# A change to a kernel

A Trainium2 kernel in raw Bass for eight cores. Each change is traced through the code before it is run; then its result is given, and at the end why.

## The inputs

From the reference program:

~~~python
kernel_name = 'mk_conv_preact_d2_conv_nchw96_61ad1a'
~~~

The reference program's inputs, by name, type and shape, before any split over the cores:

~~~text
x: float32 [2, 96, 96, 96]
L0_conv_W_in: float32 [96, 384]
L0_conv_b_in: float32 [384]
L0_conv_w_dw: float32 [192, 1, 3, 3]
L0_conv_b_dw: float32 [192]
L0_conv_A_log: float32 [768, 16]
L0_conv_Dp: float32 [768]
L0_conv_W_x: float32 [768, 38]
L0_conv_W_delta: float32 [6, 768]
L0_conv_b_delta: float32 [768]
L0_conv_ln_g: float32 [192]
L0_conv_ln_b: float32 [192]
L0_conv_W_out: float32 [192, 96]
L1_conv_xw: float32 [256, 96]
L1_conv_xb: float32 [256]
L1_conv_bcw: float32 [512, 96]
L1_conv_bcb: float32 [512]
L1_conv_dw: float32 [256, 96]
L1_conv_db: float32 [256]
L1_conv_yw: float32 [256, 256]
L1_conv_yb: float32 [256]
L1_conv_mw: float32 [256, 1024]
L1_conv_mb: float32 [256]
L1_conv_gw: float32 [256, 1024]
L1_conv_gb: float32 [256]
L1_conv_ow: float32 [96, 256]
L1_conv_ob: float32 [96]
~~~

## The kernel

This version passes the check below. Parts that the changes do not touch are left out, as marked.

~~~python
from contextlib import ExitStack
import concourse.bass as bass
from concourse import mybir
F32, F32R = mybir.dt.float32, mybir.dt.float32r
ALU = mybir.AluOpType
ACT = mybir.ActivationFunctionType
C, H, W = 96, 96, 96
L = H * W
D = 192
N = 16
EPS = 1e-5
BATCHES, CORES = 2, 8
QUARTERS = CORES // BATCHES
R4 = 4 * W
NR = L // R4
HH = H // 2
PW = W + 2
XR = 5
XB = (HH + 2) // XR
Z_EARLY = 3
SET_AT = {NR // 2 - 5: 0, NR // 2 - 2: 1}
T = 512
# ... lines 23 to 48 stand in the diff
DIRS = (0, 2, 1, 3)
SW = 2 * R4
NS = L // SW
HRING, CRING = 6, 2
LQ = L // QUARTERS
PIECES = 6
TM = LQ // PIECES
YRING = 3
K_ID, K_REV, K_GM, K_MEAN, K_EPS, K_ONE = 0, 128, 256, 256 + C, 384 + C, 385 + C
K_END = K_ONE + 1
ARENA = 48000
ENGINES = 5
def vmamba_then_s6(nc, x, win, wdw, wdv, v192, wxp, alog, dp, wdel, wout, w1, b1, yw, yb, wt, bm, ow, ob, const, inner,
                   pick, out):
    ctx = ExitStack()
    with ctx:
        def sb(name, shape):
            return ctx.enter_context(nc.sbuf_tensor(name, shape, F32))
        def sem(name):
            return ctx.enter_context(nc.semaphore(name))
        u_d = nc.dram_tensor("u_d", [D, L], F32).ap()
        bc_d = nc.dram_tensor("bc_d", [2, N, T], F32).ap()
        z_d = nc.dram_tensor("z_d", [D, L], F32).ap()
        yf_d = nc.dram_tensor("yf_d", [D, L], F32).ap()
        yb_d = nc.dram_tensor("yb_d", [D, L], F32).ap()
# ... lines 74 to 76 left out
        cst = sb("cst", [128, K_END])
        ident = cst[:, K_ID:K_ID + 128]
        flip = cst[:, K_REV:K_REV + 128]
# ... lines 80 to 84 left out
        wz = sb("wz", [C, D])
        wzs = sb("wzs", [C, D])
        bzs = sb("bzs", [128, 2])
        taps = sb("taps", [128, 2, 9])
        vec = sb("vec", [128, 8])
        wx = sb("wx", [128, 2, 3, XC])
        wdl = sb("wdl", [97, KT * 128])
        aneg = sb("aneg", [128, N * KT])
# ... lines 93 to 99 stand in the diff
        gn = sb("gn", [C, 8])
        b1t = sb("b1t", [128, 8])
        b1s = sb("b1s", [128, 8])
        nb1 = sb("nb1", [128, 2])
        zero = sb("zero", [128, 1])
        ybt = sb("ybt", [128, 2])
        bmt = sb("bmt", [128, 4])
        bmf = sb("bmf", [128, 4])
        owt = sb("owt", [128, 2, C])
        obt = sb("obt", [C, 1])
        arena = sb("arena", [128, ARENA])
        arena_at = nc.sbuf_base - 4 * ARENA
        def lay(at, sizes):
            out_ = []
            for n in sizes:
                out_.append(arena[:, at:at + n])
                at += n
            assert at <= ARENA, at
            return out_
# ... lines 119 to 131 left out
        (p_mf,) = lay(ARENA - 8 * 512, [8 * 512])
# ... lines 133 to 135 left out
        step = 6 * PW + 4
        at_rows = ARENA - 8 * 512 - 1904
        at_taps = at_rows + 4 * step
        x_rows_hi = [part_at(f"x_rows_hi_{q}", at_rows + q * step, [C + 1, 6, PW]) for q in range(2)]
# ... lines 140 to 160 stand in the diff
        o_rs = o_rs.rearrange("p (q t) -> p q t", q=2)
        o_sq = o_sq.rearrange("p (q j t) -> p q j t", q=2, j=2)
        o_n = o_n.rearrange("p (q j t) -> p q j t", q=N_RING, j=2)
        o_g, o_z = (v.rearrange("p (q j t) -> p q j t", q=q, j=2) for v, q in ((o_g, G_RING), (o_z, LATE_RING)))
        second, l_0 = lay(0, [2 * L, 2 * L])
# ... lines 166 to 183 left out
        m_g, m_p = (v.rearrange("p (j t) -> p j t", j=2) for v in lay(at_tail, [2 * TM, 2 * TM]))
        at_y_hi, at_y_lo = at_tail + 4 * TM, len(late) * PIECE
        y_hi, y_lo = ([part_at(f"y_{i}_{q}", at + q * 2 * PIECE, [128, 2 * NDIR, TM]) for q in range(2)]
                      for i, at in enumerate((at_y_hi, at_y_lo)))
        assert at_y_hi + 4 * PIECE <= ARENA and at_y_lo + 4 * PIECE <= at_first
        c_weights = l_w[:, 3 * LAT:4 * LAT]
        x_hi, x_lo = (part_at(f"x_{i}", at_first + i * PIECE, [C, NDIR, TM]) for i in range(2))
# ... lines 191 to 197 stand in the diff
        weights_in = sem("weights_in")
        merge_parts_in = [sem(f"merge_parts_in_{half}") for half in range(2)]
        norm_weights_in = sem("norm_weights_in")
        image_in = [sem(f"image_in_{half}") for half in range(2)]
# ... lines 202 to 236 left out
        u_in = [sem(f"u_in_{q}") for q in range(2)]
        u_reversed = sem("u_reversed")
# ... lines 239 to 270 stand in the diff
        post_z_in = [sem(f"post_z_in_{q}") for q in range(LATE_RING)]
        post_ways_sum = sem("post_ways_sum")
# ... lines 273 to 318 left out
        def barrier(eng, index):
            eng.drain().then_inc(phase_done, 1)
            eng.wait_ge(phase_done, ENGINES * (index + 1))
        def wait(eng, semaphore, count):
            if count > 0:
                eng.wait_ge(semaphore, count)
        def is_state(g):
            return 0 <= g < NCH * N
        def piece(step, table):
            for m in (step // N + 1, (step + LEAD) // N + 1):
# ... lines 329 to 339 stand in the diff
        def conv_rows(r):
            return p_xp[:, 4 * r:4 * r + 6, :]
        def backward(v, s):
            return v[:, ::-1][:, s * SW:(s + 1) * SW]
        def columns(v, i, width, back=False):
            at = bass.ds(W - width - i * width if back else i * width, width)
# ... lines 346 to 359 left out
        post = [*range(1, NCH - 1), 0, NCH - 1]
# ... lines 361 to 370 left out
        def _(sp):
# ... lines 372 to 403 left out
            def store_set(set_):
# ... lines 405 to 410 left out
                else:
                    for half in range(2):
                        sp.wait_ge(sets_silu, 3 + half)
                        rows = slice(half * HH // 2, (half + 1) * HH // 2)
# ... lines 415 to 433 left out
            for q in range(2):
                sp.wait_ge(z_stored[q], 32 * NCH // 2)
            barrier(sp, 0)
            def load_u(m):
                wait(sp, du_ready, KT * (m - 1))
                wait(sp, xdbl_psum, m - 1)
                u, fwd, bwd = uu[:, m % 2], bass.ds(m * T, T), bass.ds(L - T - m * T, T)
                for to, of in ((u[:, 0, :], u_d[0:128, fwd]), (u[0:64, 1, :], u_d[128:D, fwd]),
                               (u[:, 2, :], u_d[0:128, bwd]), (u[64:128, 3, :], u_d[128:D, bwd])):
                    sp.dma_start(to, of).then_inc(u_in[m % 2], 16)
            def store_b(m):
# ... lines 445 to 460 stand in the diff
            load_u(1)
            store_b(0)
            for c in range(NCH):
                for p in range(N // 2):
                    spread_b(c, p)
                    if p == 0 and c + 2 < NCH:
                        load_u(c + 2)
                if c + 1 < NCH:
# ... lines 469 to 471 left out
            def load_sums(c):
                at, q = bass.ds(post[c] * T, T), in_slot(c)
# ... lines 474 to 485 stand in the diff
            def load_later_sums(c):
                if c:
                    load_sums(c)
            def load_late(c):
                at, late = bass.ds(post[c] * T, T), c % LATE_RING
                wait(sp, post_gated, 2 * (c - LATE_RING + 1))
                sp.dma_start(o_z[:, late, 0, :], z_d[0:128, at]).then_inc(post_z_in[late], 16)
                sp.dma_start(o_z[0:64, late, 1, :], z_d[128:D, at]).then_inc(post_z_in[late], 16)
                sp.dma_start(xr[:, at], x[0, :, at]).then_inc(post_z_in[late], 16)
# ... lines 495 to 515 left out
        def _(pool):
            pool.memset(p_xp, 0.0).then_inc(pads_zeroed, 1)
            pool.wait_ge(taps_high, 1)
            pool.tensor_tensor(taps_lo, p_wa, taps_hi.bitcast(F32), ALU.subtract).then_inc(taps_split, 1)
            for r in range(NR // 2):
                pool.wait_ge(rows_high, r + 1)
                wait(pool, conv_psum, r - 1)
# ... lines 523 to 576 stand in the diff
                for j, n_ in halves:
                    pool.wait_ge(post_scaled, 2 * c + j + 1)
                    norm = o_n[0:n_, c % N_RING, j, :]
                    pool.tensor_tensor(norm, norm, o_z[0:n_, c % LATE_RING, j, :], ALU.mult).then_inc(post_gated, 1)
# ... lines 581 to 588 left out
            def gather(to, rows, column, arrived):
                numbers = bass.IndirectOffsetOnAxis(ap=picked[0:to.shape[0], column:column + 1], axis=0)
                pool.indirect_dma_start(to, None, rows, numbers).then_inc(arrived, 16)
# ... lines 592 to 612 left out
        def _(act):
# ... lines 614 to 630 left out
            def silu_set(set_):
                for half in range(2):
                    act.wait_ge(tap_added, set_ * 18 + 17 + half)
                    rows = p_ac[:, set_, half * HH // 2:(half + 1) * HH // 2, :]
# ... lines 635 to 651 left out
            for r2 in range(NR // 4):
                for q in range(2):
# ... lines 654 to 659 left out
                    act.activation(p_us[:, q, :], bank[q][:, 0:R4], ACT.Silu, bias=vec[:, 6:7]).then_inc(silu_done, 1)
                    if r2 * 2 + q in SET_AT:
                        silu_set(SET_AT[r2 * 2 + q])
            barrier(act, 0)
            def copy_xdbl(m):
# ... lines 665 to 758 stand in the diff
                for j, n_ in halves:
                    act.wait_ge(post_centred, 2 * c + j + 1)
                    act.activation(o_sq[0:n_, c % 2, j, :], o_g[0:n_, c % G_RING, j, :], ACT.Square).then_inc(post_square, 1)
            def one_over_deviation(c):
                act.wait_ge(post_var, c + 1)
                wait(act, post_norm, 2 * (c - 1))
                act.activation(o_rs[:, c % 2, :], bank[2 + c % 2][:, :], ACT.Ln, bias=eps).then_inc(post_ln, 1)
                act.wait_ge(post_ln, c + 1)
                act.activation(o_rs[:, c % 2, :], o_rs[:, c % 2, :], ACT.Exp, scale=-0.5).then_inc(post_rstd, 1)
            def scale_norm(c):
                wait(act, post_out, c - N_RING + 1)
                for j, n_ in halves:
                    act.wait_ge(post_norm, 2 * c + j + 1)
                    act.activation(o_n[0:n_, c % N_RING, j, :], o_g[0:n_, c % G_RING, j, :], ACT.Identity,
                                   bias=vec[0:n_, 4 + j:5 + j], scale=vec[0:n_, 2 + j:3 + j]).then_inc(post_scaled, 1)
# ... lines 774 to 779 left out
            def gates(ct, r):
                i, at = ct * NR + r, slice(r * R4, (r + 1) * R4)
# ... lines 782 to 835 left out
        def _(dve):
# ... lines 837 to 885 left out
            for set_ in range(2):
                dve.wait_ge(projection_copied, XB * (set_ + 1))
                for tap in range(9):
                    for half in range(2):
                        r0, n_ = half * HH // 2, HH // 2
                        rows = p_ac[:, set_, r0:r0 + n_, :]
                        moved = p_x2[:, set_, r0 + tap // 3:r0 + tap // 3 + n_, tap % 3:tap % 3 + W]
                        if tap == 0:
                            dve.tensor_scalar(rows, moved, taps[:, set_, 0:1], None, ALU.mult).then_inc(tap_added, 1)
                        else:
                            dve.wait_ge(tap_added, set_ * 18 + (tap - 1) * 2 + half + 1)
                            dve.scalar_tensor_tensor(rows, moved, taps[:, set_, tap:tap + 1], rows, ALU.mult, ALU.add) \
                                .then_inc(tap_added, 1)
            barrier(dve, 0)
            dve.memset(xd[64:96, :], 0.0)
# ... lines 901 to 979 stand in the diff
                for j, n_ in halves:
                    dve.wait_ge(post_ways_sum, 2 * c + j + 1)
                    dve.scalar_tensor_tensor(o_g[0:n_, c % G_RING, j, :], o_in[0:n_, in_slot(c), 0, j, :], dsum[0:n_, j:j + 1],
                                             o_in[0:n_, in_slot(c), 1, j, :], ALU.mult, ALU.add).then_inc(post_sum, 1)
            def centre(c):
                dve.wait_ge(post_mean, c + 1)
                for j, n_ in halves:
                    g = o_g[0:n_, c % G_RING, j, :]
                    dve.tensor_tensor(g, g, bank[c % 2][0:n_, :], ALU.subtract).then_inc(post_centred, 1)
# ... lines 989 to 1013 left out
            def inputs(ct, r):
                i, at = ct * NR + r, slice(r * R4, (r + 1) * R4)
# ... lines 1016 to 1024 left out
            def scan(ct, d, s):
                n, at = turn_of[ct, d, s], slice(s * SW, (s + 1) * SW)
                before = turn_of[ct, d, s - 1] if s else None
                wait(dve, l1_stored[n % HRING], 16 * (n // HRING))
                wait(dve, l1_scanned, max(n - 1, before + 1 if s else 0))
                start = l_h[:, before % HRING, SW - 1:SW] if s else zero[:, :]
                if d < 2:
                    dve.wait_ge(l1_v, ct * NR + 2 * (s + 1) if d == 0 else (ct + 1) * NR)
                    a, v = ((backward(w, s) if d else w[:, at]) for w in (l_a[ct], l_v[ct]))
                else:
                    c = copy_of[ct, d, s]
                    dve.wait_ge(l1_columns_copied, c + 1)
                    a, v = (l_cp[:, c % CRING, i, ::-1 if d == 3 else 1] for i in ((0, 1) if ct == 0 else (1, 0)))
                dve.tensor_tensor_scan(l_h[:, n % HRING, :], a, v, start, ALU.mult, ALU.add).then_inc(l1_scanned, 1)
# ... lines 1039 to 1101 left out
        def _(pe):
# ... lines 1103 to 1126 left out
            def project_z(c):
                pe.wait_ge(z_bias, 1)
                wait(pe, z_silu, 2 * (c - 1))
                at = slice(c * T, (c + 1) * T)
# ... lines 1131 to 1137 left out
            for i in range(2 * XB):
# ... lines 1139 to 1141 left out
                if i < XB:
                    for half in range(2):
                        at = half * HH + row
                        mm = pe.matmul(bank[2 + i % 2][64 * half:64 * half + 64, 0:XR * PW], p_wi[:, 128:D],
                                       p_xp[:, at:at + XR, :].rearrange("p h w -> p (h w)"), start=True, stop=True)
                else:
                    mm = pe.matmul(bank[2 + i % 2][:, 0:XR * PW], p_wi[:, 0:128],
                                   p_xp[:, HH + row:HH + row + XR, :].rearrange("p h w -> p (h w)"), start=True, stop=True)
                mm.then_inc(projection_psum, 1)
            pe.wait_ge(taps_split, 1)
            pe.wait_ge(merge_bias, 1)
            for r2 in range(NR // 4):
                for q in range(2):
# ... lines 1155 to 1159 left out
                    for tap in range(9):
                        hi, lo = taps_hi[:, tap, :], taps_lo[:, tap, :]
                        xh, xl = (v[q][:, tap // 3:tap // 3 + 4, tap % 3:tap % 3 + W] for v in (x_rows_hi, x_rows_lo))
                        for i, (w, x_) in enumerate(((hi, xh), (hi, xl), (lo, xh))):
# ... lines 1164 to 1267 stand in the diff
                pe.matmul(to, w[0], v[:, 0, :], start=True, stop=False)
                return pe.matmul(to, w[1], v[0:64, 1, :], start=False, stop=True)
            def mean(c):
                pe.wait_ge(post_sum, 2 * (c + 1))
                wait(pe, post_centred, 2 * (c - 1))
                over_channels(bank[c % 2][:, :], ones, o_g[:, c % G_RING]).then_inc(post_mean, 1)
            def variance(c):
                pe.wait_ge(post_square, 2 * (c + 1))
                wait(pe, post_ln, c - 1)
                over_channels(bank[2 + c % 2][:, :], ones, o_sq[:, c % 2]).then_inc(post_var, 1)
            def project_out(c):
                pe.wait_ge(post_gated, 2 * (c + 1))
                wait(pe, x1_ready, c - 1)
                over_channels(bank[4 + c % 2][0:C, :], w_out, o_n[:, c % N_RING]).then_inc(post_out, 1)
# ... lines 1282 to 1285 left out
            def gate_bias():
                for j in range(8):
                    mm = pe.matmul(WB[1][:, j:j + 1], l_w[:, j * 128:(j + 1) * 128], gn[:, 0:1], start=True, stop=True)
# ... lines 1289 to 1353 left out
    order = [g * D + c for g in range(4) for c in range(128)]
    order += [g * D + 128 + c for g in (0, 2, 1, 3) for c in range(64)]
    order = np.array(order)
# ... lines 1357 to 1405 left out
        for piece in range(PIECES):
# ... lines 1407 to 1419 left out
~~~

## The check

Each version is built for the chip and then run in the instruction-level simulator with its race detector on. The run must end, and the outputs must be finite and agree with the reference within bounds. A version can fail by a data race, a semaphore race, a deadlock, NaN or inf, wrong values, a read of memory that it has not written, or a refusal by the build. The simulator fills memory that was never written with NaN and refuses most reads of bytes that still belong to an earlier tile.

## Change 1, to the kernel above

~~~diff
--- before.py
+++ after.py
@@ -23,26 +23,23 @@
 TB = T // 128
 NCH = L // T
 KT = 4 * D // 128
-KD = 4
-ORDER = (4, 5, 0, 1, 2, 3)
+HALF = KT // 2
+PAIRS = KT // 2
 UC = 384
 DTR, B0, C0, XC = 6, 32, 64, 80
 LEAD = 7
-DELTA_AT = {-4: 0, -1: 1, 1: 2, 4: 3, 7: 4, 9: 5}
+DELTA_AT = {2 * k: k for k in range(KT)}
 def later(table, steps):
     return {at + steps: what for at, what in table.items()}
-XDBL_AT, TURN_BC_AT = {-6: 0}, {3: 0}
-ABS_EXP_AT, LOG_AT, REST_AT, DT_AT, DU_AT = (later(DELTA_AT, steps) for steps in (1, 2, 4, 5, 6))
-TURN_AT = {4: 0, 7: 1}
-LAST_AT = 2
-BACK_AT = {6: 0, 9: 1, 11: 2}
+XDBL_AT, TURN_C_AT = {-3: 0}, {-2: 0}
+ABS_EXP_AT, LOG_AT, FINISH_AT, DU_AT = (later(DELTA_AT, steps) for steps in (0, 1, 2, 3))
+Y_OUT_AT = 1
 STEPS = range(-N - LEAD - 1, (NCH + 1) * N)
-EXP_ORDER, SCAN_ORDER = (4, 0, 1, 5, 2, 3), (0, 1, 4, 2, 3, 5)
-EXP_DONE, SCAN_DONE = ({k: order.index(k) + 1 for k in range(KT)} for order in (EXP_ORDER, SCAN_ORDER))
 ADD, SUM, MEAN, CENTRE, SQUARE, VAR, RSTD, NORM, SCALE, GATE, OUT, RESIDUAL = 0, 0, 1, 2, 2, 3, 4, 5, 5, 6, 7, 8
 LATE = GATE - 2
 LAST_LAG = RESIDUAL
 IN_RING, N_RING, G_RING, LATE_RING = 3, 3, 8, 4
+SC_RING = 8
 LAT = 256
 NPASS = LAT // 128
 NDIR = 4
@@ -93,7 +90,7 @@
         dps = sb("dps", [128, 2, 4])
         dsum = sb("dsum", [128, 2])
         carry = sb("carry", [128, N, KT])
-        bct = sb("bct", [128, 2, TB, 2 * N])
+        cct = sb("cct", [128, 3, TB, N])
         wo = sb("wo", [128, 2, C])
         bnst = sb("bnst", [C, NCH * 6])
         mv = sb("mv", [C, 2])
@@ -140,21 +137,15 @@
         x_rows_lo = [part_at(f"x_rows_lo_{q}", at_rows + (2 + q) * step, [C + 1, 6, PW]) for q in range(2)]
         taps_hi, taps_lo = (part_at(f"taps_{i}", at_taps + i * 9 * 128, [C + 1, 9, 128]) for i in range(2))
         assert at_taps + 2 * 9 * 128 <= ARENA
-        (dt, du, dut, duT, dbu, dA, h, bb, dg, sc, yT, uu, xd, ee, ll, qq, ys) = lay(0, [
-            2 * KT * T, 2 * KD * T, 2 * T, 2 * TB * 256, 2 * KD * T, 2 * 2 * T, 2 * KT * T, 4 * T, 2 * T, 2 * UC, 2 * TB * UC,
-            2 * 4 * T, T, 2 * T, 2 * T, 2 * T, 3 * T])
-        dt = dt.rearrange("p (q k t) -> p q k t", q=2, k=KT)
-        du = du.rearrange("p (q k t) -> p q k t", q=2, k=KD)
-        dut = dut.rearrange("p (k t) -> p k t", k=2)
-        duT = duT.rearrange("p (q b d) -> p q b d", q=2, b=TB)
-        dbu = dbu.rearrange("p (q k t) -> p q k t", q=2, k=KD)
-        dA = dA.rearrange("p (q k t) -> p q k t", q=2, k=2)
-        h = h.rearrange("p (q k t) -> p q k t", q=2, k=KT)
+        (dt, du, dbu, h, bb, sc, ee, ww, ll, uu, xd, ys) = lay(0, [
+            2 * KT * T, 2 * KT * T, 2 * KT * T, 2 * KT * T, 4 * T, SC_RING * UC, 2 * T, 2 * T, 2 * T, 2 * 4 * T,
+            T, PAIRS * T])
+        dt, du, dbu, h = (v.rearrange("p (q k t) -> p q k t", q=2, k=KT) for v in (dt, du, dbu, h))
         bb = bb.rearrange("p (q i t) -> p q i t", q=2, i=2)
-        dg, sc, ee, ll, qq = (v.rearrange("p (q t) -> p q t", q=2) for v in (dg, sc, ee, ll, qq))
-        yT = yT.rearrange("p (q b c) -> p q b c", q=2, b=TB)
+        sc = sc.rearrange("p (q c) -> p q c", q=SC_RING)
+        ee, ww, ll = (v.rearrange("p (q t) -> p q t", q=2) for v in (ee, ww, ll))
         uu = uu.rearrange("p (q j t) -> p q j t", q=2, j=4)
-        ys = ys.rearrange("p (k t) -> p k t", k=3)
+        ys = ys.rearrange("p (k t) -> p k t", k=PAIRS)
         (o_g, o_sq, o_rs, o_n, o_z, o_in) = lay(L, [
             G_RING * 2 * T, 4 * T, 2 * T, N_RING * 2 * T, LATE_RING * 2 * T, IN_RING * 6 * T])
         o_in = o_in.rearrange("p (q i j t) -> p q i j t", q=IN_RING, i=3, j=2)
@@ -191,7 +182,7 @@
         c_hi, c_lo = (part_at(f"c_{i}", at_first + 2 * PIECE + i * LAT, [C, LAT]) for i in range(2))
         assert 2 * PIECE + 2 * LAT <= WEIGHTS
         bank = [ctx.enter_context(nc.psum_tensor(f"bank{i}", [128, T], F32)) for i in range(8)]
-        P, DA, DB, Y, DELTA, TURN = bank[0:2], bank[2:4], bank[4], bank[5], bank[6], bank[7]
+        P, DA, Y, MIX = bank[0:2], bank[2:4], bank[4:7], bank[7]
         WB = bank[6:8]
         ZP = (bank[4:6], bank[6:8])
         phase_done = sem("phase_done")
@@ -239,32 +230,25 @@
         xdbl_psum = sem("xdbl_psum")
         xdbl_copied = sem("xdbl_copied")
         B_stored = sem("B_stored")
-        BC_turned_psum = sem("BC_turned_psum")
-        BC_turned = sem("BC_turned")
+        C_turned_psum = sem("C_turned_psum")
+        C_turned = sem("C_turned")
         delta_psum = sem("delta_psum")
         abs_done = sem("abs_done")
         exp_neg_done = sem("exp_neg_done")
+        one_plus_exp = sem("one_plus_exp")
         ln_done = sem("ln_done")
-        rounded_one_plus_exp = sem("rounded_one_plus_exp")
-        log_rest_ready = sem("log_rest_ready")
-        softplus_main = sem("softplus_main")
+        softplus_head = sem("softplus_head")
+        softplus_rest = sem("softplus_rest")
         dt_ready = sem("dt_ready")
         du_ready = sem("du_ready")
-        duT_psum = sem("duT_psum")
-        duT_ready = sem("duT_ready")
         B_spread = [sem(f"B_spread_{q}") for q in range(2)]
-        diag_ready = sem("diag_ready")
-        dBu_by_tensor = sem("dBu_by_tensor")
-        dBu_by_pool = sem("dBu_by_pool")
+        dBu_ready = sem("dBu_ready")
         decay_ready = sem("decay_ready")
         scanned = sem("scanned")
         carry_kept = sem("carry_kept")
         h_turned = sem("h_turned")
-        y_added_by_vector = sem("y_added_by_vector")
-        y_scaled_by_scalar = sem("y_scaled_by_scalar")
-        y_added_by_tensor = sem("y_added_by_tensor")
-        y_last_block_copied = sem("y_last_block_copied")
-        y_turned_back = sem("y_turned_back")
+        y_scaled = sem("y_scaled")
+        y_added = sem("y_added")
         y_copied = sem("y_copied")
         y_stored = sem("y_stored")
         post_in = [sem(f"post_in_{q}") for q in range(IN_RING)]
@@ -329,11 +313,11 @@
                 if 0 <= m < NCH and step - (m - 1) * N in table:
                     return m, table[step - (m - 1) * N]
             return None
-        def back(step):
-            c, n = step // N - 1, step % N
-            return (c, BACK_AT[n]) if 0 <= c < NCH and n in BACK_AT else None
         def delta_bank(m, i):
-            return DA[1] if m == 0 and i % 2 else DELTA
+            return DA[1] if m == 0 and i % 2 else MIX
+        def u_of(m, k):
+            u = uu[:, m % 2]
+            return u[:, 2, ::-1] if k in (2, 3) else u[:, k // 4, :]
         def z_with(r):
             rest = NCH - Z_EARLY
             return range(Z_EARLY + rest * r // (NR // 2), Z_EARLY + rest * (r + 1) // (NR // 2))
@@ -445,16 +429,16 @@
                 sp.wait_ge(xdbl_copied, m + 1)
                 sp.dma_start(bc_d[m % 2], xd[B0:B0 + N, :]).then_inc(B_stored, 16)
             def store_y(c):
-                fwd, bwd = bass.ds(c * T, T), bass.ds(L - T - c * T, T)
-                sp.wait_ge(y_copied, 3 * (c + 1))
-                sp.dma_start(yf_d[0:128, fwd], ys[:, 0, :]).then_inc(y_stored, 16)
-                sp.dma_start(yb_d[0:128, bwd], ys[:, 1, :]).then_inc(y_stored, 16)
-                sp.dma_start(yf_d[128:D, fwd], ys[0:64, 2, :]).then_inc(y_stored, 16)
-                sp.dma_start(yb_d[128:D, bwd], ys[64:128, 2, :]).then_inc(y_stored, 16)
+                at = bass.ds(c * T, T)
+                sp.wait_ge(y_copied, PAIRS * (c + 1))
+                sp.dma_start(yf_d[0:128, at], ys[:, 0, :]).then_inc(y_stored, 16)
+                sp.dma_start(yb_d[0:128, at], ys[:, 1, :]).then_inc(y_stored, 16)
+                sp.dma_start(yf_d[128:D, at], ys[0:64, 2, :]).then_inc(y_stored, 16)
+                sp.dma_start(yb_d[128:D, at], ys[64:128, 2, :]).then_inc(y_stored, 16)
             def spread_b(c, p):
                 pair = c * (N // 2) + p
                 sp.wait_ge(B_stored, 16 * (c + 1))
-                wait(sp, dBu_by_pool, 4 * (pair - 1))
+                wait(sp, dBu_ready, 4 * (pair - 1))
                 sp.dma_start(bb[:, pair % 2, :, :], bc_d[c % 2, p * 2:p * 2 + 2, :].unsqueeze(0).broadcast_to([128, 2, T])) \
                     .then_inc(B_spread[pair % 2], 16)
             load_u(0)
@@ -474,12 +458,13 @@
                 wait(sp, post_sum, 2 * (c - IN_RING + 1))
                 if post[c] in (0, NCH - 1):
                     sp.wait_ge(y_stored, 64 * NCH)
-                for i, of in enumerate((u_d, yf_d, yb_d)):
-                    sp.dma_start(o_in[:, q, i, 0, :], of[0:128, at]).then_inc(post_in[q], 16)
-                    sp.dma_start(o_in[0:64, q, i, 1, :], of[128:D, at]).then_inc(post_in[q], 16)
+                back = bass.ds(L - T - post[c] * T, T)
+                for i, (of, where) in enumerate(((u_d, at), (yf_d, at), (yb_d, back))):
+                    sp.dma_start(o_in[:, q, i, 0, :], of[0:128, where]).then_inc(post_in[q], 16)
+                    sp.dma_start(o_in[0:64, q, i, 1, :], of[128:D, where]).then_inc(post_in[q], 16)
             sp.wait_ge(y_stored, 64 * (NCH - 1))
             sp.wait_ge(du_ready, KT * NCH)
-            sp.wait_ge(BC_turned_psum, NCH)
+            sp.wait_ge(xdbl_psum, NCH)
             load_sums(0)
             store_y(NCH - 1)
             barrier(sp, 1)
@@ -523,54 +508,37 @@
                 pool.tensor_tensor(x_rows_lo[r % 2], conv_rows(r), x_rows_hi[r % 2].bitcast(F32), ALU.subtract) \
                     .then_inc(rows_split, 1)
             barrier(pool, 0)
-            def rest_of_log(m, i):
-                if m == 0:
-                    return
-                pool.wait_ge(rounded_one_plus_exp, KT * m + i + 1)
-                pool.tensor_tensor(qq[:, i % 2, :], ee[:, i % 2, :], qq[:, i % 2, :], ALU.subtract).then_inc(log_rest_ready, 1)
-            def finish_dt(m, i):
-                k, q = ORDER[i], m % 2
-                if m == 0:
-                    return
-                pool.wait_ge(log_rest_ready, KT * m + i + 1)
-                pool.wait_ge(softplus_main, KT * m + i + 1)
-                wait(pool, decay_ready, KT * N * (m - 1))
-                pool.tensor_tensor(dt[:, q, k, :], ll[:, i % 2, :], qq[:, i % 2, :], ALU.add).then_inc(dt_ready, 1)
             def times_u(m, i):
-                k, q = ORDER[i], m % 2
-                u = uu[:, q, 2, ::-1] if k in (2, 3) else uu[:, q, k // KD, :]
                 pool.wait_ge(dt_ready, KT * m + i + 1)
-                if k < KD:
-                    wait(pool, dBu_by_pool, 2 * N * (m - 1))
-                else:
-                    wait(pool, duT_psum, 2 * (m - 1) + k - KD + 1)
-                pool.tensor_tensor(du[:, q, k, :] if k < KD else dut[:, k - KD, :], dt[:, q, k, :], u,
-                                   ALU.mult).then_inc(du_ready, 1)
-            def state(c, n):
-                g, pair = c * N + n, c * (N // 2) + n // 2
-                pool.wait_ge(du_ready, KT * (c + 1))
+                wait(pool, dBu_ready, 2 * N * (m - 1))
+                pool.tensor_tensor(du[:, m % 2, i, :], dt[:, m % 2, i, :], u_of(m, i), ALU.mult).then_inc(du_ready, 1)
+            def keep_carry(g):
+                pool.wait_ge(scanned, KT * (g + 1))
+                pool.tensor_copy(carry[:, g % N, :], h[:, g % 2, :, T - 1]).then_inc(carry_kept, 1)
+            def state(g):
+                c, n = divmod(g, N)
+                pair = g // 2
                 if n % 2 == 0:
                     pool.wait_ge(B_spread[pair % 2], 16 * (pair // 2 + 1))
-                b = bb[:, pair % 2, n % 2, :].unsqueeze(1).broadcast_to([128, 2, T])
+                b = bb[:, pair % 2, n % 2, :].unsqueeze(1).broadcast_to([128, HALF, T])
                 for half in range(2):
-                    ks = slice(2 * half, 2 * half + 2)
-                    wait(pool, scanned, KT * (g - 2) + max(SCAN_DONE[2 * half], SCAN_DONE[2 * half + 1]))
-                    pool.tensor_tensor(dbu[:, g % 2, ks, :], du[:, c % 2, ks, :], b, ALU.mult).then_inc(dBu_by_pool, 1)
+                    ks = slice(half * HALF, (half + 1) * HALF)
+                    pool.wait_ge(du_ready, KT * c + (half + 1) * HALF)
+                    wait(pool, scanned, KT * (g - 2) + (half + 1) * HALF)
+                    pool.tensor_tensor(dbu[:, g % 2, ks, :], du[:, c % 2, ks, :], b, ALU.mult).then_inc(dBu_ready, 1)
             for step in STEPS:
-                if is_state(step):
-                    state(*divmod(step, N))
-                if made := piece(step, DT_AT):
-                    finish_dt(*made)
+                if is_state(step - 1):
+                    keep_carry(step - 1)
+                if is_state(step + 1):
+                    state(step + 1)
                 if made := piece(step, DU_AT):
                     times_u(*made)
-                if made := piece(step, REST_AT):
-                    rest_of_log(*made)
             barrier(pool, 1)
             def add_ways(c):
                 q = in_slot(c)
                 pool.wait_ge(post_in[q], 96 * (c // IN_RING + 1))
                 for j, n_ in halves:
-                    forward, backward_ = o_in[0:n_, q, 1, j, :], o_in[0:n_, q, 2, j, :]
+                    forward, backward_ = o_in[0:n_, q, 1, j, :], o_in[0:n_, q, 2, j, ::-1]
                     pool.tensor_tensor(forward, forward, backward_, ALU.add).then_inc(post_ways_sum, 1)
             def gate(c):
                 pool.wait_ge(post_z_in[c % LATE_RING], 48 * (c // LATE_RING + 1))
@@ -665,94 +633,81 @@
                 act.wait_ge(xdbl_psum, m + 1)
                 wait(act, delta_psum, KT * m)
                 wait(act, B_stored, 16 * m)
-                act.copy(xd[0:XC, :], TURN[0:XC, :]).then_inc(xdbl_copied, 1)
+                act.copy(xd[0:XC, :], MIX[0:XC, :]).then_inc(xdbl_copied, 1)
             def reverse_rest(m):
                 act.wait_ge(u_in[m % 2], 64 * (m // 2 + 1))
                 act.copy(uu[64:128, m % 2, 1, :], uu[64:128, m % 2, 3, ::-1]).then_inc(u_reversed, 1)
-            def copy_bc(m):
-                act.wait_ge(BC_turned_psum, m + 1)
-                wait(act, y_added_by_vector, 3 * N * (m - 1))
-                rows = TURN[:, 0:TB * C].rearrange("p (b i n) -> p b i n", b=TB, i=3)[:, :, B0 // 32:C0 // 32 + 1, 0:N]
-                act.copy(bct[:, m % 2, :, :].rearrange("p b (i n) -> p b i n", i=2), rows).then_inc(BC_turned, 1)
+            def copy_c(m):
+                act.wait_ge(C_turned_psum, m + 1)
+                wait(act, y_scaled, TB * N * (m - 2))
+                turned = MIX[:, 0:TB * C].rearrange("p (b n) -> p b n", b=TB)[:, :, C0:C0 + N]
+                act.copy(cct[:, m % 3, :, :], turned).then_inc(C_turned, 1)
             def abs_of_delta(m, i):
                 item = KT * m + i
                 act.wait_ge(delta_psum, item + 1)
-                wait(act, log_rest_ready, item - 1)
+                wait(act, softplus_head, item - 1)
                 act.activation(ee[:, i % 2, :], delta_bank(m, i)[:, :], ACT.Abs).then_inc(abs_done, 1)
             def exp_of_abs(m, i):
-                item = KT * m + i
-                act.wait_ge(abs_done, item + 1)
+                act.wait_ge(abs_done, KT * m + i + 1)
                 act.activation(ee[:, i % 2, :], ee[:, i % 2, :], ACT.Exp, scale=-1.0).then_inc(exp_neg_done, 1)
-            def log_of_exp(m, i):
+            def add_one(m, i):
                 item = KT * m + i
                 act.wait_ge(exp_neg_done, item + 1)
+                wait(act, softplus_rest, item - 1)
+                act.activation(ww[:, i % 2, :], ee[:, i % 2, :], ACT.Copy, bias=1.0).then_inc(one_plus_exp, 1)
+            def log_of_sum(m, i):
+                item = KT * m + i
+                act.wait_ge(one_plus_exp, item + 1)
                 wait(act, dt_ready, item - 1)
-                act.activation(ll[:, i % 2, :], ee[:, i % 2, :], ACT.Ln, bias=1.0).then_inc(ln_done, 1)
-            def copy_dut(m, i):
-                act.wait_ge(duT_psum, 2 * m + i + 1)
-                wait(act, dBu_by_tensor, 2 * N * (m - 1))
-                act.copy(duT[:, m % 2, :, i * 128:(i + 1) * 128], TURN[:, :].rearrange("p (b d) -> p b d", b=TB)) \
-                    .then_inc(duT_ready, 1)
-            def diagonal(g):
-                c, n = divmod(g, N)
-                act.wait_ge(BC_turned, c + 1)
-                wait(act, dBu_by_tensor, 2 * (g - 1))
-                for b in range(TB):
-                    made = act.activation(dg[:, g % 2, b * 128:(b + 1) * 128], ident, ACT.Copy, scale=bct[:, c % 2, b, n:n + 1])
-                made.then_inc(diag_ready, 1)
+                act.activation(ll[:, i % 2, :], ww[:, i % 2, :], ACT.Ln).then_inc(ln_done, 1)
             def decay(g, k):
                 c, n = divmod(g, N)
-                act.wait_ge(dt_ready, KT * (c + 1))
-                if k < KD:
-                    to = DA[k % 2][:, :]
-                    wait(act, scanned, KT * g + SCAN_DONE[k - 2] if k >= 2 else KT * (g - 1) + SCAN_DONE[k + 2])
-                else:
-                    to = dA[:, g % 2, k - KD, :]
-                    wait(act, scanned, KT * (g - 2) + SCAN_DONE[k])
-                act.activation(to, dt[:, c % 2, k, :], ACT.Exp, scale=aneg[:, n * KT + k:n * KT + k + 1]) \
+                act.wait_ge(dt_ready, KT * c + (KT if g == 0 else k + 1))
+                wait(act, scanned, KT * g + k - 1)
+                act.activation(DA[k % 2][:, :], dt[:, c % 2, k, :], ACT.Exp, scale=aneg[:, n * KT + k:n * KT + k + 1]) \
                     .then_inc(decay_ready, 1)
-            def scale_last_block(g):
+            def scale_block(g, b):
                 c, n = divmod(g, N)
-                act.wait_ge(h_turned, TB * (g + 1))
-                wait(act, y_added_by_tensor, g - 1)
-                act.activation(sc[:, g % 2, :], P[1][:, 0:UC], ACT.Copy, scale=bct[:, c % 2, TB - 1, N + n:N + n + 1]) \
-                    .then_inc(y_scaled_by_scalar, 1)
-            def copy_last_block(c):
-                act.wait_ge(y_added_by_tensor, N * (c + 1))
-                wait(act, y_turned_back, 3 * (c - 1))
-                act.copy(yT[:, c % 2, TB - 1, :], Y[:, 0:UC]).then_inc(y_last_block_copied, 1)
+                use = TB * g + b
+                if n == 0:
+                    act.wait_ge(C_turned, c + 1)
+                act.wait_ge(h_turned, use + 1)
+                wait(act, y_added, use - SC_RING + 1)
+                act.activation(sc[:, use % SC_RING, :], P[b % 2][:, 0:UC], ACT.Copy, scale=cct[:, c % 3, b, n:n + 1]) \
+                    .then_inc(y_scaled, 1)
+            def copy_y(c, pair):
+                act.wait_ge(y_added, TB * N * (c + 1))
+                wait(act, y_stored, 64 * c)
+                act.copy(ys[:, pair, :], Y[pair][:, :]).then_inc(y_copied, 1)
             act.preload_act_table_set("natural_log_exp_and_others")
             act.wait_ge(carry_zeroed, 1)
             for g in STEPS:
-                if is_state(g):
-                    decay(g, 2)
-                if made := piece(g, LOG_AT):
-                    log_of_exp(*made)
+                done = g // N - 1 if g % N == Y_OUT_AT and 0 < g // N <= NCH else None
+                for k in range(2, KT):
+                    if is_state(g):
+                        decay(g, k)
+                    if done is not None and k < 2 + PAIRS:
+                        copy_y(done, k - 2)
+                    if is_state(g - 1):
+                        scale_block(g - 1, k - 2)
+                if made := piece(g + 1, XDBL_AT):
+                    reverse_rest(made[0])
+                if made := piece(g - 1, XDBL_AT):
+                    copy_xdbl(made[0])
+                if made := piece(g - 1, TURN_C_AT):
+                    copy_c(made[0])
+                if is_state(g + 1):
+                    decay(g + 1, 0)
                 if made := piece(g, ABS_EXP_AT):
                     abs_of_delta(*made)
-                if is_state(g):
-                    decay(g, 3)
+                if made := piece(g, LOG_AT):
+                    add_one(*made)
+                if is_state(g + 1):
+                    decay(g + 1, 1)
                 if made := piece(g, ABS_EXP_AT):
                     exp_of_abs(*made)
-                if g % N == LAST_AT and 0 < g // N <= NCH:
-                    copy_last_block(g // N - 1)
-                if made := piece(g - 1, XDBL_AT):
-                    copy_xdbl(made[0])
-                if made := piece(g + 1, XDBL_AT):
-                    reverse_rest(made[0])
-                if made := piece(g - 1, TURN_BC_AT):
-                    copy_bc(made[0])
-                if made := piece(g - 1, TURN_AT):
-                    copy_dut(*made)
-                if is_state(g + 1):
-                    diagonal(g + 1)
-                    decay(g + 1, 4)
-                    decay(g + 1, 0)
-                if is_state(g - 1):
-                    scale_last_block(g - 1)
-                if is_state(g + 1):
-                    decay(g + 1, 1)
-                    decay(g + 1, 5)
+                if made := piece(g, LOG_AT):
+                    log_of_sum(*made)
             barrier(act, 1)
             def square(c):
                 wait(act, post_var, c - 1)
@@ -901,79 +856,47 @@
             dve.memset(xd[96:97, :], 1.0)
             dve.memset(carry[:, :, :], 0.0).then_inc(carry_zeroed, 1)
             dve.wait_ge(carry_zeroed, 1)
-            def round_one_plus_exp(m, i):
+            def head_of_softplus(m, i):
+                dve.wait_ge(exp_neg_done, KT * m + i + 1)
+                delta = delta_bank(m, i)[:, :]
+                dve.scalar_tensor_tensor(delta, delta, 0.0, ee[:, i % 2, :], ALU.max, ALU.add).then_inc(softplus_head, 1)
+            def rest_of_softplus(m, i):
                 item = KT * m + i
-                dve.wait_ge(exp_neg_done, item + 1)
-                wait(dve, dt_ready, item - 1)
-                dve.tensor_scalar(qq[:, i % 2, :], ee[:, i % 2, :], 1.0, -1.0, ALU.add, ALU.add) \
-                    .then_inc(rounded_one_plus_exp, 1)
-            def softplus(m, i):
+                dve.wait_ge(one_plus_exp, item + 1)
+                dve.wait_ge(softplus_head, item + 1)
+                delta = delta_bank(m, i)[:, :]
+                dve.scalar_tensor_tensor(delta, ww[:, i % 2, :], -1.0, delta, ALU.add, ALU.subtract).then_inc(softplus_rest, 1)
+            def finish_softplus(m, i):
                 item = KT * m + i
                 dve.wait_ge(ln_done, item + 1)
-                dve.scalar_tensor_tensor(ll[:, i % 2, :], delta_bank(m, i)[:, :], 0.0, ll[:, i % 2, :], ALU.max, ALU.add) \
-                    .then_inc(softplus_main, 1)
-            def finish_first_dt(i):
-                dve.wait_ge(rounded_one_plus_exp, i + 1)
-                dve.tensor_tensor(qq[:, i % 2, :], ee[:, i % 2, :], qq[:, i % 2, :], ALU.subtract).then_inc(log_rest_ready, 1)
-                dve.wait_ge(log_rest_ready, i + 1)
-                dve.wait_ge(softplus_main, i + 1)
-                dve.tensor_tensor(dt[:, 0, ORDER[i], :], ll[:, i % 2, :], qq[:, i % 2, :], ALU.add).then_inc(dt_ready, 1)
+                dve.wait_ge(softplus_rest, item + 1)
+                wait(dve, decay_ready, KT * N * (m - 1))
+                wait(dve, du_ready, KT * (m - 1))
+                dve.tensor_tensor(dt[:, m % 2, i, :], ll[:, i % 2, :], delta_bank(m, i)[:, :], ALU.subtract) \
+                    .then_inc(dt_ready, 1)
             def scan(g, k):
-                c, n = divmod(g, N)
-                dve.wait_ge(decay_ready, KT * g + EXP_DONE[k])
+                n = g % N
+                dve.wait_ge(decay_ready, KT * g + k + 1)
+                dve.wait_ge(dBu_ready, 2 * g + k // HALF + 1)
                 if k == 0:
                     wait(dve, h_turned, TB * (g - 1))
-                    wait(dve, carry_kept, g - N + 1)
-                if k < KD:
-                    dve.wait_ge(dBu_by_pool, 2 * g + k // 2 + 1)
-                    a, b = DA[k % 2][:, :], dbu[:, g % 2, k, :]
-                else:
-                    dve.wait_ge(dBu_by_tensor, 2 * g + k - KD + 1)
-                    a, b = dA[:, g % 2, k - KD, :], DB[:, :]
-                dve.tensor_tensor_scan(h[:, g % 2, k, :], a, b, carry[:, n, k:k + 1], ALU.mult, ALU.add).then_inc(scanned, 1)
-            def keep_carry(g):
-                dve.wait_ge(scanned, KT * (g + 1))
-                dve.tensor_copy(carry[:, g % N, :], h[:, g % 2, :, T - 1]).then_inc(carry_kept, 1)
-            def add_y(g, b):
-                c, n = divmod(g, N)
-                y, cc = yT[:, c % 2, b, :], bct[:, c % 2, b, N + n:N + n + 1]
-                dve.wait_ge(h_turned, TB * g + b + 1)
-                if n == 0:
-                    wait(dve, y_turned_back, 3 * (c - 1))
-                    dve.tensor_scalar(y, P[b % 2][:, 0:UC], cc, None, ALU.mult).then_inc(y_added_by_vector, 1)
-                else:
-                    dve.wait_ge(y_added_by_vector, 3 * (g - 1) + b + 1)
-                    dve.scalar_tensor_tensor(y, P[b % 2][:, 0:UC], cc, y, ALU.mult, ALU.add).then_inc(y_added_by_vector, 1)
-            def copy_y(c, unit):
-                dve.wait_ge(y_turned_back, 3 * c + unit + 1)
-                wait(dve, y_stored, 64 * c)
-                dve.tensor_copy(ys[:, unit, :], TURN[:, :]).then_inc(y_copied, 1)
+                    wait(dve, carry_kept, g - 1)
+                dve.tensor_tensor_scan(h[:, g % 2, k, :], DA[k % 2][:, :], dbu[:, g % 2, k, :], carry[:, n, k:k + 1],
+                                       ALU.mult, ALU.add).then_inc(scanned, 1)
             for g in STEPS:
                 if is_state(g):
                     scan(g, 0)
+                if made := piece(g, FINISH_AT):
+                    finish_softplus(*made)
+                if is_state(g):
                     scan(g, 1)
-                if is_state(g - 1):
-                    keep_carry(g - 1)
-                    add_y(g - 1, 0)
+                if made := piece(g, LOG_AT):
+                    head_of_softplus(*made)
                 if is_state(g):
-                    scan(g, 4)
-                if is_state(g - 1):
-                    add_y(g - 1, 1)
-                if is_state(g):
-                    scan(g, 2)
+                    for k in range(2, KT):
+                        scan(g, k)
                 if made := piece(g, LOG_AT):
-                    softplus(*made)
-                if is_state(g - 1):
-                    add_y(g - 1, 2)
-                if made := piece(g, LOG_AT):
-                    round_one_plus_exp(*made)
-                    if made[0] == 0:
-                        finish_first_dt(made[1])
-                if made := back(g - 1):
-                    copy_y(*made)
-                if is_state(g):
-                    scan(g, 3)
-                    scan(g, 5)
+                    rest_of_softplus(*made)
             barrier(dve, 1)
             def add_input(c):
                 wait(dve, post_scaled, 2 * (c - G_RING + 1))
@@ -1164,104 +1087,61 @@
                             mm = pe.matmul(bank[q][:, 0:R4], w, x_, start=(tap + i == 0), stop=(tap == 8 and i == 2))
                     mm.then_inc(conv_psum, 1)
             barrier(pe, 0)
-            freed = [(phase_done, ENGINES)]
-            def take_turn_bank(until):
-                pe.wait_ge(*freed[0])
-                freed[0] = until
             def xdbl(m):
-                take_turn_bank((xdbl_copied, m + 1))
+                wait(pe, dt_ready, KT * m)
                 pe.wait_ge(u_reversed, m + 1)
-                o, u = TURN[0:XC, :], uu[:, m % 2]
+                o, u = MIX[0:XC, :], uu[:, m % 2]
                 pe.matmul(o, wx[:, 0, 0, :], u[:, 0, :], start=True, stop=False)
                 pe.matmul(o, wx[:, 0, 1, :], u[:, 1, :], start=False, stop=False)
                 pe.matmul(o, wx[:, 0, 2, :], u[:, 2, ::-1], start=False, stop=True).then_inc(xdbl_psum, 1)
-            def turn_bc(m):
-                take_turn_bank((BC_turned, m + 1))
+            def turn_c(m):
+                pe.wait_ge(xdbl_copied, m + 1)
                 for b in range(TB):
-                    mm = pe.transpose(TURN[:, b * C:(b + 1) * C], xd[0:C, b * 128:(b + 1) * 128], cst[0:C, K_ID:K_ID + C])
-                mm.then_inc(BC_turned_psum, 1)
+                    mm = pe.transpose(MIX[:, b * C:(b + 1) * C], xd[0:C, b * 128:(b + 1) * 128], cst[0:C, K_ID:K_ID + C])
+                mm.then_inc(C_turned_psum, 1)
             def delta(m, i):
-                k = ORDER[i]
-                wait(pe, softplus_main, KT * m + i - (1 if m == 0 else 0))
-                pe.wait_ge(xdbl_copied, m + 1)
-                pe.matmul(delta_bank(m, i)[:, :], wdl[:, k * 128:(k + 1) * 128], xd[0:97, :], start=True, stop=True) \
+                pe.wait_ge(C_turned, m + 1)
+                wait(pe, dt_ready, KT * m + i - (1 if m == 0 else 0))
+                pe.matmul(delta_bank(m, i)[:, :], wdl[:, i * 128:(i + 1) * 128], xd[0:97, :], start=True, stop=True) \
                     .then_inc(delta_psum, 1)
-            def turn_du(m, i):
-                take_turn_bank((duT_ready, 2 * m + i + 1))
-                pe.wait_ge(du_ready, KT * m + i + 1)
-                for b in range(TB):
-                    mm = pe.transpose(TURN[:, b * 128:(b + 1) * 128], dut[:, i, b * 128:(b + 1) * 128], ident)
-                mm.then_inc(duT_psum, 1)
-            def times_b(g, i):
-                c = g // N
-                pe.wait_ge(diag_ready, g + 1)
-                pe.wait_ge(duT_ready, 2 * (c + 1))
-                wait(pe, scanned, KT * g + (SCAN_DONE[KD] if i else 0))
-                for b in range(TB):
-                    mm = pe.matmul(DB[:, b * 128:(b + 1) * 128], duT[:, c % 2, b, i * 128:(i + 1) * 128],
-                                   dg[:, g % 2, b * 128:(b + 1) * 128], start=True, stop=True)
-                mm.then_inc(dBu_by_tensor, 1)
+            def turn(to, of, first):
+                return pe.matmul(to, of, ident, start=first, stop=True, is_transpose=True, skip_group_check=True)
             def turn_h(g, b):
                 pe.wait_ge(scanned, KT * (g + 1))
-                if b == 1:
-                    wait(pe, y_scaled_by_scalar, g)
-                else:
-                    wait(pe, y_added_by_vector, (3 * g, 0, 3 * g + 1, 3 * g + 2)[b])
+                wait(pe, y_scaled, TB * g + b - 1)
                 at = slice(b * 128, (b + 1) * 128)
-                def add(col, k, first=False):
-                    return pe.matmul(P[b % 2][:, col:col + 128], h[:, g % 2, k, at], ident, start=first, stop=True,
-                                     is_transpose=True, skip_group_check=True)
-                add(0, 0, True)
-                add(0, 1)
-                add(128, 2)
-                add(128, 3)
-                add(256, 4)
-                add(256, 5).then_inc(h_turned, 1)
-            def add_last_block(g):
+                for k in range(KT):
+                    to = P[b % 2][:, k // 2 * 128:(k // 2 + 1) * 128]
+                    mm = turn(to, h[:, g % 2, k, at], k == 0)
+                mm.then_inc(h_turned, 1)
+            def add_block(g, b):
                 c, n = divmod(g, N)
-                pe.wait_ge(y_scaled_by_scalar, g + 1)
-                if n == 0:
-                    wait(pe, y_last_block_copied, c)
-                pe.matmul(Y[:, 0:UC], ident, sc[:, g % 2, :], start=(n == 0), stop=(n == N - 1)).then_inc(y_added_by_tensor, 1)
-            def turn_back_y(c, unit):
-                take_turn_bank((y_copied, 3 * c + unit + 1))
-                pe.wait_ge(y_last_block_copied, c + 1)
-                pe.wait_ge(y_added_by_vector, 3 * N * (c + 1))
-                for b in range(TB):
-                    y = yT[:, c % 2, b, unit * 128:(unit + 1) * 128]
-                    there, back_ = slice(b * 128, (b + 1) * 128), slice((TB - 1 - b) * 128, (TB - b) * 128)
-                    if unit == 0:
-                        mm = pe.matmul(TURN[:, there], y, ident, start=True, stop=True)
-                    elif unit == 1:
-                        mm = pe.matmul(TURN[:, back_], y, flip, start=True, stop=True)
-                    else:
-                        pe.matmul(TURN[0:64, there], y[:, 0:64], ident, start=True, stop=True)
-                        mm = pe.matmul(TURN[64:128, back_], y[:, 64:128], flip, start=True, stop=True)
-                mm.then_inc(y_turned_back, 1)
+                use = TB * g + b
+                pe.wait_ge(y_scaled, use + 1)
+                for pair in range(PAIRS):
+                    if n == 0 and b == 0:
+                        wait(pe, y_copied, PAIRS * (c - 1) + pair + 1 if c else 0)
+                    mm = turn(Y[pair][:, b * 128:(b + 1) * 128], sc[:, use % SC_RING, pair * 128:(pair + 1) * 128],
+                              n == 0 and b == 0)
+                mm.then_inc(y_added, 1)
             for g in STEPS:
                 if is_state(g - 1):
                     turn_h(g - 1, 0)
-                if is_state(g):
-                    times_b(g, 0)
+                    turn_h(g - 1, 1)
+                if is_state(g - 2):
+                    add_block(g - 2, 2)
+                    add_block(g - 2, 3)
                 if is_state(g - 1):
-                    turn_h(g - 1, 1)
                     turn_h(g - 1, 2)
-                if is_state(g):
-                    times_b(g, 1)
-                if is_state(g - 1):
+                    add_block(g - 1, 0)
                     turn_h(g - 1, 3)
-                if is_state(g - 2):
-                    add_last_block(g - 2)
-                if made := back(g):
-                    turn_back_y(*made)
+                    add_block(g - 1, 1)
                 if made := piece(g, XDBL_AT):
                     xdbl(made[0])
+                if made := piece(g, TURN_C_AT):
+                    turn_c(made[0])
                 if made := piece(g, DELTA_AT):
                     delta(*made)
-                if made := piece(g, TURN_AT):
-                    turn_du(*made)
-                if made := piece(g, TURN_BC_AT):
-                    turn_bc(made[0])
             barrier(pe, 1)
             ones, w_out = (mean192, mean192[0:64, :]), (wo[:, 0, :], wo[0:64, 1, :])
             def over_channels(to, w, v):
~~~

### Trace

1. Hunks in order.
 - Constants: `ORDER`, `KD` and the scan orders go. `DELTA_AT` becomes 0,2,..,10 and `SC_RING = 8` is new.
 - `bct` becomes `cct` with three slots.
 - The phase-1 arena is laid out anew.
 - Banks become `P`=0-1, `DA`=2-3, `Y`=4-6, `MIX`=7.
 - Semaphores are renamed and added.
 - `u_of` replaces `back`.
 - SP: `store_y` stores yb in scan order, `load_sums` reads it at `back`, and the last wait is on `xdbl_psum`.
 - Pool: keeps the carry, makes all dbu, and reverses yb in `add_ways`.
 - ACT: new softplus steps, all scaling by C, and the y copies.
 - DVE: only scans and softplus.
 - PE: `turn_h`, then `add_block`, which accumulates y in PSUM.

2. Space. KT=6, T=512. Four arrays of 6144 floats end at 24576, bb at 26624, sc at 29696, ee/ww/ll at 32768, uu at 36864, xd at 37376, ys at 38912. ARENA is 48000, so it fits. `cct` holds 192 floats where `bct` held 256.

3. Does `load_sums(0)`, issued before `barrier(sp, 1)`, overwrite live phase-1 data? o_in starts at 9216+18432=27648 with slots of 3072. Slot 0 would hit sc and ee; slot 2 is 33792..36864, wholly inside uu. `in_slot` is left out. In the old layout slots 0 and 1 lay on yT, which the old waits did not cover, while slot 2 lay on uu and the head of xd, matching the old waits. With slot 2, uu's readers are `times_u`, `xdbl` and `reverse_rest`, covered by `du_ready` 108 and `xdbl_psum` 18 (`xdbl` waits `u_reversed`); xd now starts exactly at 36864, so the dropped transpose wait is not needed.

4. Step table. `piece` gives local = step-16(m-1). For chunk 0, xdbl is at -19, the C turn at -18, deltas at -16..-6, finishes at -14..-4 and du at -13..-3. Pool makes state 0 at step -1. For chunk m, the last du is at local 13 and the first state is made at local 15, so each is issued in time.

5. MIX bank. `xdbl(m)` waits `dt_ready` 6m, so every delta of m-1 has been read. `turn_c` waits `xdbl_copied`, `delta` waits `C_turned` m+1 and the previous item's `dt_ready`. Chunk 0 alternates MIX and DA[1] and waits `dt_ready` i-1, which frees the bank used two items back. DA[1] is next written by `decay(0, 1)`, and `KT if g == 0` waits for all six finishes. No two engines meet on a bank here.

6. Softplus. Head is max(δ,0)+e, rest is (w-1)-head, finish is ln w-rest = max(δ,0)+ln w+(e-(w-1)). For e=1e-9, w=1 and the result is e, so the small tail is kept. Each DVE instruction has one tensor input in PSUM. The Trainium skill's PSUM page allows only one, so these are legal. `ACT.Copy` with an immediate bias fits scale·in+bias.

7. Are ee, ww and ll reused too soon? `abs_of_delta` waits `softplus_head` item-1. The other reader of ee, `add_one`, was awaited by `log_of_sum` through `one_plus_exp` on the same queue. ww waits `softplus_rest` item-1; its other reader is the Ln of item-2. `delta_psum` for this item implies `dt_ready` of item-2, which implied `ln_done`. ll waits `dt_ready` item-1. All three are ordered.

8. dt and du. `finish_softplus` waits `decay_ready` 96(m-1) and `du_ready` 6(m-1), so both readers of chunk m-2 are done. `times_u` waits `dBu_ready` 32(m-1). Pool already issued those states before step 16(m-1)+3.

9. Scan and carry. `scan(g, 0)` waits `h_turned` 4(g-1) and `carry_kept` g-1: states through g-2 have left h[g%2], by PE and by Pool. carry[n] for state g-16 lies within that count. `decay(g, k)` waits `scanned` 6g+k-1, so scan k-2 on its bank is done; at k=0 that is scan(g-1,4). dbu waits 6(g-2)+3 or +6. These counts agree.

10. P, sc and Y. `turn_h(g, b)` waits `y_scaled` 4g+b-1, so use-2 of that bank was read. Only k=0 starts: it clears the bank's bits, k=1 adds, k=2 overwrites at 128, and so on. sc waits `y_added` use-7, meaning use-8 was consumed. In Y, the start at n=0, b=0 clears the whole bank's bits, as the skill's PSUM page states, so blocks 1-3 overwrite first and later states add. The data are fp32; the skill's no-accumulation rule concerns 1- and 2-byte transposes. Blocks go 0,1 at PE step g+1 and 2,3 at g+2 before the next state's 0, so `y_added` rises in `use` order.

11. Does the chunk turn deadlock? Take g=17, done=0. ACT does decay(17,2), `copy_y(0, 0)` waiting `y_added` 64, then scale(16,0). PE at step 17 first turns (16,0) and (16,1), then adds (15,2) and (15,3), whose scaling was ACT step 16; that reaches 64. Next turn (16,2) needs scale(16,0), which follows. `add_block(16, 0)` waits `y_copied` 1, 2, 3, from ACT k=2, 3, 4; k=4's scale(16,2) needs only turn (16,2), already issued. scale(16,3) comes after. No cycle. At the end, g=289 copies chunk 17 within STEPS.

12. Other cross-queue orders at a middle step. Pool at step s needs DVE through s-1. DVE scan(s) needs Pool step s-1 and ACT step s-1. PE delta at s needs DVE finish at s, which needs ACT's Ln at s-1. ACT's abs at s follows scales that need only PE instructions before delta. DVE's rest comes after scan 5, while ACT's `add_one` needs only scan 4. No loop closes.

13. cct: slot m%3 waits `y_scaled` 64(m-2), so chunk m-3 is finished. `scale_block` waits `C_turned` at n=0.

14. y order. k0+k1 are forward, k2+k3 backward, and k4+k5 hold forward in 0:64 and backward in 64:128, which matches `order`. Stored time cT+t is position L-1-cT-t; reading at L-T-pT with `::-1` restores it. For p=1..16 the yb chunk is 16..1, covered by 64·17; 0 and 17 wait for 64·18. ys waits `y_stored` 64c; the in-loop `store_y` call is left out, but the later wait of 64·17 shows that 17 calls precede it.

15. Weighing: no fault found in the printed lines. The riskiest access is the reuse of Y by `add_block` at a chunk's start, closed by `wait(pe, y_copied, PAIRS * (c - 1) + pair + 1 if c else 0)`. The early `load_sums(0)` into uu is next, closed by `sp.wait_ge(du_ready, KT * NCH)` and `sp.wait_ge(xdbl_psum, NCH)`. The remaining doubt is in left-out lines; a pass is forecast.

Verdict before the run: it passes the check (chance of passing: 84 in 100).

### Result

The version passed the check. It also gave the right result on a Trainium2 chip.

## Why change 1 passed

A near version failed with a data race:

~~~text
RaceCondition: Single-core race (core 0)
WRITE(arena) without proper synchronization with prior op READ(arena) that updates y_stored to 1104, but this WRITE only waited on y_stored >= 1088. Both are SDMA packets (numbered per (queue, engine) ring, over the whole run, in the order their producers registered them): prior is packets on HWDGE queue of SP (qSPDynamicHW) engines 0,1,2,3,4,5,6,7,8,9,10,11,12,13,14,15 (#392 on engine 0); current is packets on HWDGE queue of SP (qSPDynamicHW) engines 0,1,2,3,4,5,6,7,8,9,10,11,12,13,14,15 (#397 on engine 0): the two DMAs spray these bytes over their engines differently (or the simulator does n [cut]
[cut]
~~~

From that version to this one:

~~~diff
--- before.py
+++ after.py
@@ -40,5 +40,5 @@
 LAST_LAG = RESIDUAL
 IN_RING, N_RING, G_RING, LATE_RING = 3, 3, 8, 4
-SC_RING = 4
+SC_RING = 8
 LAT = 256
 NPASS = LAT // 128
@@ -138,7 +138,7 @@
         taps_hi, taps_lo = (part_at(f"taps_{i}", at_taps + i * 9 * 128, [C + 1, 9, 128]) for i in range(2))
         assert at_taps + 2 * 9 * 128 <= ARENA
-        (dt, du, dbu, h, bb, sc, ee, ww, ll, ys, uu, xd) = lay(0, [
-            2 * KT * T, 2 * KT * T, 2 * KT * T, 2 * KT * T, 4 * T, SC_RING * UC, 2 * T, 2 * T, 2 * T, PAIRS * T,
-            2 * 4 * T, T])
+        (dt, du, dbu, h, bb, sc, ee, ww, ll, uu, xd, ys) = lay(0, [
+            2 * KT * T, 2 * KT * T, 2 * KT * T, 2 * KT * T, 4 * T, SC_RING * UC, 2 * T, 2 * T, 2 * T, 2 * 4 * T,
+            T, PAIRS * T])
         dt, du, dbu, h = (v.rearrange("p (q k t) -> p q k t", q=2, k=KT) for v in (dt, du, dbu, h))
         bb = bb.rearrange("p (q i t) -> p q i t", q=2, i=2)
~~~

The easiest place to break is `ys` at the phase end. `store_y(NCH - 1)` issues the last four reads of `ys` and nothing printed awaits them before the next `load_sums`. Only `post[c] in (0, NCH - 1)` adds `sp.wait_ge(y_stored, 64 * NCH)`. Earlier loads know 64·17 = 1088. Safety must therefore come from placement.

`o_in` covers floats 27648..36864, in slots of 3072. Here the sizes `[..., 2 * 4 * T, T, PAIRS * T]` with `SC_RING = 8` put `ys` at 37376..38912, above every slot.

In the near version `ys` came before `uu` and `SC_RING` was 4, so `ys` lay at 31232..32768, inside slot 1 (30720..33792). The message reports an SP DMA write that knew only 1088, against an `arena` read that raises `y_stored` to 1104: the first store of the last call. The likely pair is `ys[:, 0, :]` at 31232..31744 and the write `o_in[0:64, q, i, 1, :]` with i = 0 in slot 1, the same columns. Packets #392 and #397 fit that: four stores, one load, then this one.

Both edits matter. The new order with a ring of 4 would put `ys` at 35840..37376, its first 1024 floats under slot 2 (not run). The rule: queue order does not order two DMAs that, as the message puts it, spray the shared bytes over their engines differently; the completion semaphore does.

The trace in hindsight. The passing forecast rests on broad checks, but the real risk was only half closed. Step 2 places `ys` at 37376..38912 and step 3 places `o_in`; neither compares them for loads after the last `store_y`. Step 3 asks only about `load_sums(0)`, and infers slot 2 from the old layout and waits, since `in_slot` is left out. Step 15's two risks are not the one the near run exposed.

Step 12 is false where it says "DVE scan(s) needs Pool step s-1 and ACT step s-1": `decay(g, k)` for k = 2..5 is issued in ACT's own step g, and `scan` waits `KT * g + k + 1`. The absence of a cycle still stands, as the run ended. The pass settles the doubt about left-out lines for this check.

To carry over. When a phase's arena is laid out anew, compare every buffer with a DMA still outstanding at the phase end, stores as well as loads, against the next phase's slots, and ask which semaphore count each later load has waited for.
